# Gated cross-attention, then a top-two mixture of experts plus shared expert

A Trainium2 kernel in raw Bass, and a series of changes to it. Each change is traced through the code, then its result is given.

The kernel runs each engine's program in its own block, and explicit semaphores order the engines. The attention phase takes 16 batches of 256 tokens through a software pipeline: `iterations` unrolls the edge steps and loops over the middle ones, and `Batch` gives each stage its batch number and its slot out of three. Tokens are then sorted by expert through scattered rows in `xs_d`, and a table in `tab` gives each expert's first tile of 128 rows and the tile after its last. The expert phase walks the routed tiles, stored to `ys_d` through the single buffer `y_s`, then 32 shared tiles, whose results `combine` merges with two gathered rows per token using buffers that alternate by tile parity. The float32 operands of the projections and the expert products are split into high and low parts, and each product is summed from three matmuls in PSUM.

## The inputs

The reference program's inputs, by name, type and shape:

~~~text
x: float32 [16, 256, 256]
ctx_1024: float32 [16, 256, 256]
g_xattn: float32 [1]
g_ffn: float32 [1]
L0_xattn_Wq: float32 [256, 256]
L0_xattn_bq: float32 [256]
L0_xattn_Wk: float32 [256, 256]
L0_xattn_bk: float32 [256]
L0_xattn_Wv: float32 [256, 256]
L0_xattn_bv: float32 [256]
L0_xattn_Wo: float32 [256, 256]
L0_xattn_bo: float32 [256]
L0_ffn_w_router: float32 [256, 8]
L0_ffn_w1: float32 [8, 256, 512]
L0_ffn_w3: float32 [8, 256, 512]
L0_ffn_w2: float32 [8, 512, 256]
L0_ffn_ws1: float32 [256, 512]
L0_ffn_ws3: float32 [256, 512]
L0_ffn_ws2: float32 [512, 256]
~~~

## The kernel

This version passes the check below. Parts that the changes do not touch are left out, as marked.

~~~python
from contextlib import ExitStack
import numpy as np
import concourse.bass as bass
from concourse import mybir
F32 = mybir.dt.float32
F32R = mybir.dt.float32r
I32 = mybir.dt.int32
U32 = mybir.dt.uint32
ALU = mybir.AluOpType
ACT = mybir.ActivationFunctionType
AX = mybir.AxisListType.X
P = 128
NB, L, E = 16, 256, 256
H, D = 16, 16
NX, HID = 8, 512
TC = L // P
EC = E // P
FC = HID // P
NTOK = NB * L
R = 3
PVW = 32
REG = NTOK + 2 * P
NT = (2 * NTOK) // P + 2 * NX
WSZ = 2 * EC * HID + FC * E
W3O, W2O = EC * HID, 2 * EC * HID
NST = NTOK // P
C_ID, C_UP, C_ONE, C_MROW = 0, P, 2 * P, 3 * P
C_EB = C_MROW + H
C_TRI = C_EB + NX
C_THR = C_TRI + NX * NX
NTHR = NTOK // P + 1
C_TI = C_THR + NTHR
C_MH = C_TI + NT
CW = C_MH + 1
T_ROW, T_B, T_E, T_Z = 0, NT, NT + NX, NT + 2 * NX
T_P = T_Z + NX
T_L3, T_L1 = T_P + NX, T_P + NX + 1
TW = T_L1 + 1
def constants():
# ... lines 40 to 47 left out
    c[:, C_THR:C_THR + NTHR] = np.arange(NTHR) * P
    c[:, C_TI:C_TI + NT] = np.arange(NT)
    c[:, C_MH] = -0.5
    return c
def moved(e, sem, value):
    if isinstance(value, int) and value <= 0:
        return
    e.wait_ge(sem, value)
class Batch:
    def __init__(self, j, c):
        self.b = 3 * j + c if not isinstance(j, int) else 3 * j + c
        self.slot = c % R
        self.turn = j + c // R
    def n(self, per=1, k=0):
        return self.b * per + k
def build(nc, x, ctxT, gates, wT, bqk, bvo, wr, wall, cst, out):
    with ExitStack() as keep:
        def sem(name):
            return keep.enter_context(nc.semaphore(name))
        def sb(stack, name, shape, dt=F32):
            return stack.enter_context(nc.sbuf_tensor(name, shape, dt))
        qk_d = nc.dram_tensor("qk_d", (R, 8, P, L), F32, kind="Internal").ap()
        xs_d = nc.dram_tensor("xs_d", (NX * REG, E), F32, kind="Internal").ap()
        ys_d = nc.dram_tensor("ys_d", (NT * P, E), F32, kind="Internal").ap()
        xn2_d = nc.dram_tensor("xn2_d", (NTOK, E), F32, kind="Internal").ap()
        x2_d = nc.dram_tensor("x2_d", (NTOK, E), F32, kind="Internal").ap()
        wts_d = nc.dram_tensor("wts_d", (NTOK, 2), F32, kind="Internal").ap()
        idx_d = nc.dram_tensor("idx_d", (NTOK, 2), I32, kind="Internal").ap()
        K = sb(keep, "consts", [P, CW])
# ... lines 77 to 175 left out
        bank = [keep.enter_context(nc.psum_tensor(f"bank{i}", [P, 512], F32)) for i in range(8)]
# ... lines 177 to 190 left out
        ss_ps = sem("ss_ps"); exp_ok = sem("exp_ok"); pv_ps = sem("pv_ps"); ot_ok = sem("ot_ok")
        oq_ps = sem("oq_ps"); o_ok = sem("o_ok"); oT_ps = sem("oT_ps"); oTh_ok = sem("oTh_ok")
        oTl_ok = sem("oTl_ok"); op_ps = sem("op_ps"); xb_ok = sem("xb_ok")
        x2_ok = sem("x2_ok"); xn2_ok = sem("xn2_ok"); row_st = sem("row_st")
        xn2T_ps = sem("xn2T_ps"); xn2T_ok = sem("xn2T_ok"); lg_ps = sem("lg_ps"); lgd_ok = sem("lgd_ok")
        ex_ok = sem("ex_ok"); oh_ok = sem("oh_ok"); rk_ps = sem("rk_ps"); slot_ok = sem("slot_ok")
        wts_st = sem("wts_st"); sc_done = sem("sc_done"); acc_ok = sem("acc_ok")
        chain = sem("chain")
        cnt_ps = sem("cnt_ps"); tab_ok = sem("tab_ok"); z_done = sem("z_done"); ys_zero = sem("ys_zero"); idx_ok = sem("idx_ok"); idx_st = sem("idx_st")
        w_in = sem("w_in"); w_used = sem("w_used"); w_ok = sem("w_ok")
        xg_in = sem("xg_in"); xt_ps = sem("xt_ps"); xh_ok = sem("xh_ok"); xl_ok = sem("xl_ok")
        h1_ps = sem("h1_ps"); h3_ps = sem("h3_ps"); sg_ok = sem("sg_ok"); g_ok = sem("g_ok")
        gT_ps = sem("gT_ps"); gh_ok = sem("gh_ok"); gl_ok = sem("gl_ok"); w2_ps = sem("w2_ps")
        y_ok = sem("y_ok"); y_st = sem("y_st"); ysh_ok = sem("ysh_ok")
        mg_in = [sem(f"mg_in{i}") for i in range(2)]; yg_in = [sem(f"yg_in{i}") for i in range(2)]
        spare_ok = sem("spare_ok"); cmb_ok = sem("cmb_ok"); o_st = [sem(f"o_st{i}") for i in range(2)]
        block = keep.enter_context(nc.Block())
        def iterations(e, one):
            for i in range(-3, 1):
                one(0, i)
            with e.Fori(0, 4) as j:
                for c in range(1, 4):
                    one(j, c)
            for i in range(13, NB + 1):
                one(0, i)
        def stage(j, c, ahead):
            if isinstance(j, int) and not 0 <= 3 * j + c + ahead < NB:
                return None
            return Batch(j, c + ahead)
        @block.sync
        def _(sp):
            sp.dma_start(K[:, :], cst).then_inc(k_in, 16)
            sp.dma_start(gt[:, :], gates).then_inc(k_in, 16)
# ... lines 224 to 228 left out
            def load_x(n):
                moved(sp, xn_ok, n.n())
                sp.dma_start(x_s[:, :, :], x[bass.ds(n.b, 1)].rearrange("b (t p) d -> p (b t) d", p=P)).then_inc(x_in, 16)
            for w in range(4):
                moved(sp, wt_used, w)
                sp.dma_start(wt_raw[:, :, :], wT[w]).then_inc(wt_in, 16)
            def one(j, c):
                A, B, C, X, S = (stage(j, c, k) for k in (2, 1, 0, 3, -1))
                if X:
                    load_x(X)
                if A:
                    moved(sp, ch_ok, A.n())
                    moved(sp, cl_ok, A.n())
                    sp.dma_start(c_s[:, :, :], ctxT[bass.ds(A.b, 1)].rearrange("b (c p) t -> p (b c) t", p=P)).then_inc(c_in, 16)
                if S:
                    sp.wait_ge(x2_ok, S.n(1, 1))
                    sp.dma_start(x2_d[bass.ds(S.n(L), L), :].rearrange("(t p) d -> p t d", p=P), x2_s[:, :, :]).then_inc(row_st, 16)
                    sp.wait_ge(xn2_ok, S.n(1, 1))
                    sp.dma_start(xn2_d[bass.ds(S.n(L), L), :].rearrange("(t p) d -> p t d", p=P), xn2_s[:, :, :]).then_inc(row_st, 16)
                if C:
                    sp.dma_start(ys_d[bass.ds(C.n(NT * P // NB), NT * P // NB), :].rearrange("(t p) d -> p t d", p=P), zero[:, :, :]).then_inc(ys_zero, 16)
                    moved(sp, x2_ok, C.n())
                    sp.dma_start(xr_s[:, :, :], x[bass.ds(C.b, 1)].rearrange("b (t p) d -> p (b t) d", p=P)).then_inc(xr_in, 16)
                if A:
                    moved(sp, ss_ps, A.n(H, -(R - 1) * H))
                    for s in (qh_ok, ql_ok, kh_ok, kl_ok):
                        sp.wait_ge(s, A.n(1, 1))
                    sp.dma_start(qk_d[A.slot].rearrange("c p t -> p c t"), qk_s[:, :, :].bitcast(F32)).then_inc(qk_st, 16)
                    sp.wait_ge(qk_st, A.n(16, 16))
                    for side, terms in ((0, (0, 1, 0)), (1, (0, 0, 1))):
                        for par in range(2):
                            for term, half in enumerate(terms):
                                c8 = 4 * side + 2 * half
                                rows = qk_d[A.slot, c8:c8 + 2].rearrange("c p t -> (c p) t")
                                rows = rows.rearrange("(s q d) t -> q d s t", q=2, d=D)[par]
                                r0 = 64 * par + D * term
                                dst = (q4[A.slot][r0:r0 + D, :, :] if side == 0
                                       else k4[A.slot][r0:r0 + D, par:H:2, :])
                                sp.dma_start(dst.bitcast(F32), rows).then_inc(stk[A.slot], 16)
                if S:
                    sp.wait_ge(slot_ok, S.n(1, 1))
                    sp.dma_start(wts_d[bass.ds(S.n(L), L), :].rearrange("(t p) d -> p t d", p=P), wts[:, :, :]).then_inc(wts_st, 16)
                if B:
                    sp.wait_ge(mT_ok, B.n(1, 1))
                    for par in range(2):
                        sp.dma_start(q4[B.slot][P - 2 + par:P - 1 + par, :, :].bitcast(F32), mT[8 * par:8 * par + 8, :].bitcast(F32)).then_inc(mrow, 16)
            iterations(sp, one)
            sp.wait_ge(tab_ok, 1)
            sp.wait_ge(sc_done, NB * 64)
            for k in range(NX):
                z = sp.value_load(tab[0:1, T_Z + k:T_Z + k + 1], min_val=0, max_val=NX * REG - 2 * P)
                sp.dma_start(xs_d[bass.ds(z, 2 * P), :].rearrange("(t p) d -> p t d", p=P), zero[:, 0:2, :]).then_inc(z_done, 16)
            sp.wait_ge(z_done, 16 * NX)
            sp.wait_ge(ys_zero, NB * 16)
            total = sp.value_load(tab[0:1, T_E + NX - 1:T_E + NX], min_val=2 * NX, max_val=NT)
            def tile_row(u):
                return sp.value_load(tab[0:1, bass.ds(u, 1)], min_val=0, max_val=NX * REG - P)
            def load_routed(u):
                r = tile_row(u)
                moved(sp, xt_ps, u)
                sp.dma_start(xg[:, :], xs_d[bass.ds(r, P), :]).then_inc(xg_in, 16)
            def load_shared(k):
                sp.wait_ge(xt_ps, total + k)
                sp.dma_start(xg[:, :], xn2_d[bass.ds(k * P, P), :]).then_inc(xg_in, 16)
            def store_y(u):
                sp.wait_ge(y_ok, u + 1)
                sp.dma_start(ys_d[bass.ds(u * P, P), :], y_s[:, :]).then_inc(y_st, 16)
            for u in range(3):
                load_routed(u)
            sp.wait_ge(idx_ok, 1)
            sp.dma_start(idx_d.rearrange("(t p) k -> p t k", p=P), gidx[:, :, :]).then_inc(idx_st, 16)
            with sp.Fori(3, total) as u:
                load_routed(u)
                store_y(u - 3)
            sp.wait_ge(row_st, NB * 32)
            last3 = sp.value_load(tab[0:1, T_L3:T_L3 + 1], min_val=2 * NX - 3, max_val=NT - 3)
            for k in range(3):
                load_shared(k)
# ... lines 307 to 310 left out
        def _(pe):
            def three(out, lhs, rhs, n, first=True, last=True):
                r = None
                for k in range(n):
                    (ah, al), (bh, bl) = lhs(k), rhs(k)
                    pe.matmul(out, ah, bh, start=first and k == 0, stop=False)
                    pe.matmul(out, al, bh, start=False, stop=False)
                    r = pe.matmul(out, ah, bl, start=False, stop=last and k == n - 1)
                return r
# ... lines 320 to 322 left out
            def one(j, c):
                A, B, C, S = (stage(j, c, k) for k in (2, 1, 0, -1))
# ... lines 325 to 343 left out
                def values(g):
                    if C:
                        pe.wait_ge(exp_ok, C.n(H, 4 * g + 4))
                        moved(pe, ot_ok, C.n(4, g - 1))
                        for kc in range(TC):
                            for i in range(4):
                                h = 4 * g + i
                                r = pe.matmul(OT[g % 2][PVW * i:PVW * (i + 1), 0:L], v_s[C.slot][:, kc, h, :],
                                              pT[:, h % 8, kc * L:(kc + 1) * L], start=kc == 0, stop=kc == TC - 1)
                        r.then_inc(pv_ps, 1)
                def transposes(bnk, src, done):
                    for ic in range(EC):
                        for t in range(TC):
                            r = pe.transpose(bnk[:, ic * L + t * P:ic * L + (t + 1) * P],
                                             src[:, t, ic * P:(ic + 1) * P], ident)
                    r.then_inc(done, 1)
                def project(bnk, w, src_h, src_l, done):
                    for oc in range(EC):
                        r = three(bnk[:, oc * L:(oc + 1) * L],
                                  lambda k: (wt_h[:, w, k, oc * P:(oc + 1) * P], wt_l[:, w, k, oc * P:(oc + 1) * P]),
                                  lambda k: (src_h[:, k, :], src_l[:, k, :]), EC)
                    r.then_inc(done, 1)
                def project_rows(bnk, w, src_h, src_l, done):
                    for t in range(TC):
                        r = three(bnk[:, t * E:(t + 1) * E],
                                  lambda k: (src_h[:, k, t * P:(t + 1) * P], src_l[:, k, t * P:(t + 1) * P]),
                                  lambda k: (wt_h[:, w, k, :], wt_l[:, w, k, :]), EC)
                    r.then_inc(done, 1)
# ... lines 372 to 430 left out
            iterations(pe, one)
            pe.wait_ge(acc_ok, NB)
            pe.matmul(T1[:, 0:NX], K[:, C_ONE:C_ONE + P], acc[:, :], start=True, stop=True).then_inc(cnt_ps, 1)
            pe.wait_ge(tab_ok, 1)
            def transpose_x(u):
                pe.wait_ge(xg_in, u * 16 + 16)
                moved(pe, xl_ok, u)
                for k in range(EC):
                    r = pe.transpose(psX[:, k * P:(k + 1) * P], xg[:, k * P:(k + 1) * P], ident)
                r.then_inc(xt_ps, 1)
            def up(u, p):
                pe.wait_ge(xl_ok, u + 1)
                moved(pe, g_ok, u)
                for ps, off, done in ((psH1, 0, h1_ps), (psH3, W3O, h3_ps)):
                    three(ps[:, :], lambda k: (xg_h[:, k, :], xg_l[:, k, :]),
                          lambda k: (w_h[p][:, off + k * HID:off + (k + 1) * HID],
                                     w_l[p][:, off + k * HID:off + (k + 1) * HID]), EC).then_inc(done, 1)
            def down(u, p):
                pe.wait_ge(gl_ok, u + 1)
                moved(pe, y_ok, u)
                three(psY[:, 0:E], lambda k: (gT_h[:, k, :], gT_l[:, k, :]),
                      lambda k: (w_h[p][:, W2O + k * E:W2O + (k + 1) * E],
                                 w_l[p][:, W2O + k * E:W2O + (k + 1) * E]), FC).then_inc(w2_ps, 1)
            def transpose_g(u):
                pe.wait_ge(g_ok, u + 1)
                moved(pe, gl_ok, u)
                for k in range(FC):
                    r = pe.transpose(psG[:, k * P:(k + 1) * P], gg[:, k * P:(k + 1) * P], ident)
                r.then_inc(gT_ps, 1)
            def tile(u, p, before, last=None, after=True):
                up(u, p)
                if before is not None:
                    down(u - 1 if last is None else last, before)
                if after:
                    transpose_x(u + 1)
                transpose_g(u)
            def expert(k, p, before):
                tb = pe.value_load(tab[0:1, bass.ds(k + T_B, 1)], min_val=0, max_val=NT - 2)
                te = pe.value_load(tab[0:1, bass.ds(k + T_E, 1)], min_val=2, max_val=NT)
                last = pe.value_load(tab[0:1, bass.ds(k + T_P, 1)], min_val=0, max_val=NT - 3)
                pe.wait_ge(w_ok, k + 1)
                tile(tb, p, before, last)
                with pe.Fori(tb + 1, te) as u:
                    tile(u, p, p)
            transpose_x(0)
            expert(0, 0, None)
            with pe.Fori(0, (NX - 2) // 2) as kk:
                expert(2 * kk + 1, 1, 0)
                expert(2 * kk + 2, 0, 1)
            expert(NX - 1, 1, 0)
            total = pe.value_load(tab[0:1, T_E + NX - 1:T_E + NX], min_val=2 * NX, max_val=NT)
            last = pe.value_load(tab[0:1, T_L1:T_L1 + 1], min_val=2 * NX - 1, max_val=NT - 1)
            pe.wait_ge(w_ok, NX + 1)
            tile(total, 0, 1, last)
            with pe.Fori(1, NST - 1) as k:
                tile(total + k, 0, 0)
            tile(total + (NST - 1), 0, 0, after=False)
            down(total + (NST - 1), 0)
        @block.scalar
        def _(act):
            act.wait_ge(k_in, 96)
            act.activation(gate[:, :], gt[:, :], ACT.Tanh).then_inc(gate_ok, 1)
            for w in range(4):
                act.wait_ge(wt_in, 16 * (w + 1))
                act.activation(wt_h[:, w, :, :], wt_raw[:, :, :], ACT.Copy).then_inc(wt_ok, 1)
            def one(j, c):
                A, B, C, S = (stage(j, c, k) for k in (2, 1, 0, -1))
                def probs(h):
                    if C:
                        act.wait_ge(ss_ps, C.n(H, h + 1))
                        moved(act, pv_ps, C.n(4, h // 4 - 1))
                        act.activation(pT[:, h % 8, :], SS[h % 2][:, :], ACT.Exp, scale=D ** -0.5).then_inc(exp_ok, 1)
                def head_out(g):
                    if C:
                        act.wait_ge(pv_ps, C.n(4, g + 1))
                        moved(act, oq_ps, C.n(2, 0))
                        act.activation(oT_s[:, g, :], OT[g % 2][:, 0:L], ACT.Copy).then_inc(ot_ok, 1)
                for h in range(H):
                    probs(h)
                    if h in (6, 10, 14):
                        head_out((h - 6) // 4)
                    if h == 2 and A:
                        act.wait_ge(xnT_ps, A.n(1, 1))
                        moved(act, q_ps, A.n())
                        act.activation(xnT_h[:, :, :], T0[:, :].rearrange("p (c t) -> p c t", c=EC), ACT.Copy).then_inc(xnTh_ok, 1)
                    if h == 3 and A:
                        act.wait_ge(c_in, A.n(16, 16))
                        moved(act, v_ps, A.n())
                        act.activation(c_h[:, :, :], c_s[:, :, :], ACT.Copy).then_inc(ch_ok, 1)
                    if h == 4 and S:
                        act.wait_ge(xn2T_ps, S.n(1, 1))
                        moved(act, lg_ps, S.n())
                        act.activation(xn2T[:, :, :], T1[:, :].rearrange("p (c t) -> p c t", c=EC), ACT.Copy).then_inc(xn2T_ok, 1)
                    if h in (6, 8) and A:
                        ps, done, ok, bnk, side = ((q_ps, None, qh_ok, T0, 0), (k_ps, None, kh_ok, T1, 1))[h == 8]
                        act.wait_ge(ps, A.n(1, 1))
                        moved(act, qk_st, A.n(16))
                        for oc in range(EC):
                            r = act.activation(qk_s[:, 4 * side + oc, :], bnk[:, oc * L:(oc + 1) * L], ACT.Identity,
                                               bias=bqk_s[:, 2 * side + oc:2 * side + oc + 1])
                        r.then_inc(ok, 1)
                    if h == 11 and S:
                        act.wait_ge(lgd_ok, S.n(1, 1))
                        act.activation(ex[:, :, :], lgd[:, :, :], ACT.Exp).then_inc(ex_ok, 1)
                if B:
                    act.wait_ge(mT_ps, B.n(1, 1))
                    moved(act, mrow, B.n(32))
                    act.activation(mT[:, :], T1[0:H, 0:L], ACT.Copy, scale=-1.0).then_inc(mT_ok, 1)
                head_out(3)
                if C:
                    act.wait_ge(oT_ps, C.n(1, 1))
                    moved(act, op_ps, C.n())
                    act.activation(oT_h[:, :, :], T0[:, :].rearrange("p (c t) -> p c t", c=EC), ACT.Copy).then_inc(oTh_ok, 1)
# ... lines 544 to 546 left out
            def x_high(u):
                act.wait_ge(xt_ps, u + 1)
                moved(act, h3_ps, u)
                act.activation(xg_h[:, :, :], psX[:, 0:E].rearrange("p (c t) -> p c t", c=EC), ACT.Copy).then_inc(xh_ok, 1)
            def silu(u):
                act.wait_ge(h1_ps, u + 1)
                moved(act, g_ok, u)
                act.activation(sg[:, :], psH1[:, :], ACT.Silu).then_inc(sg_ok, 1)
            def g_high(u):
                act.wait_ge(gT_ps, u + 1)
                moved(act, w2_ps, u)
                act.activation(gT_h[:, :, :], psG[:, :].rearrange("p (c t) -> p c t", c=FC), ACT.Copy).then_inc(gh_ok, 1)
            def y_routed(u):
                act.wait_ge(w2_ps, u + 1)
                moved(act, y_st, u * 16)
                act.activation(y_s[:, :], psY[:, 0:E], ACT.Copy).then_inc(y_ok, 1)
            def y_shared(k, p):
                act.wait_ge(w2_ps, total + k + 1)
                moved(act, cmb_ok, k)
                act.activation(ysh[p][:, :], psY[:, 0:E], ACT.Copy).then_inc(y_ok, 1)
            def store_out(k, p):
                act.wait_ge(cmb_ok, k + 2)
                act.dma_start(out[bass.ds(k * P, P), :], o_o[p][:, :]).then_inc(o_st[p], 16)
            def load_parts(k, p):
                moved(act, cmb_ok, k)
                act.dma_start(ig[p][:, :], idx_d[bass.ds(k * P, P), :]).then_inc(mg_in[p], 16)
                act.dma_start(wg[p][:, :], wts_d[bass.ds(k * P, P), :]).then_inc(mg_in[p], 16)
                act.dma_start(x2g[p][:, :], x2_d[bass.ds(k * P, P), :]).then_inc(mg_in[p], 16)
            x_high(0)
            silu(0)
            x_high(1)
            g_high(0)
            with act.Fori(1, total) as u:
                silu(u)
                y_routed(u - 1)
                x_high(u + 1)
                g_high(u)
            act.wait_ge(row_st, NB * 32)
            act.wait_ge(wts_st, NB * 16)
            act.wait_ge(idx_st, 16)
            load_parts(0, 0)
            silu(total)
            y_routed(act.value_load(tab[0:1, T_L1:T_L1 + 1], min_val=2 * NX - 1, max_val=NT - 1))
            x_high(total + 1)
            g_high(total)
            load_parts(1, 1)
            def shared(k, p, after=True):
                u = total + k
                silu(u)
                y_shared(k - 1, 1 - p)
                if after:
                    x_high(u + 1)
                g_high(u)
                store_out(k - 1, 1 - p)
                if after:
                    load_parts(k + 1, 1 - p)
            with act.Fori(0, (NST - 2) // 2) as jj:
                shared(2 * jj + 1, 1)
                shared(2 * jj + 2, 0)
            shared(NST - 1, 1, after=False)
            y_shared(NST - 1, 1)
            store_out(NST - 1, 1)
            act.wait_ge(o_st[0], 16 * (NST // 2))
            act.wait_ge(o_st[1], 16 * (NST // 2))
        @block.vector
        def _(v):
            seen = {"base": 0, "k": 0, "j": None, "per": 0}
            def link(ins, apart=False):
                seen["k"] += 1
                ins.then_inc(chain, 1)
                at = seen["base"] + seen["k"]
                v.wait_ge(chain, at if seen["j"] is None else seen["j"] * seen["per"] + at)
                if apart:
                    v.memset(spare_v[:, :], 0.0)
            for i in range(R):
                v.memset(q4[i][:, :, :].bitcast(U32), 0)
                v.memset(k4[i][:, :, :].bitcast(U32), 0)
                link(v.memset(v_s[i][:, :, :, :], 0.0))
            v.memset(zero[:, :, :], 0.0)
            link(v.memset(acc[:, :], 0.0))
            v.engine_nop().then_inc(cmb_ok, 1)
            v.wait_ge(k_in, 96)
            for i in range(R):
                v.memset(v_s[i][:, :, :, D:D + 1], 1.0)
                r = v.tensor_copy(k4[i][96:128, :, :], K[96:128, C_MROW:C_MROW + H].unsqueeze(2).to_broadcast([32, H, L]))
            r.then_inc(cinit, 1)
            v.wait_ge(gate_ok, 1)
            link(v.tensor_scalar(gsc[:, 0:1], gate[:, 1:2], 1.0 / 3.0, None, ALU.mult))
            link(v.tensor_scalar(gsc[:, 1:2], gate[:, 1:2], 2.0 / 3.0, None, ALU.mult))
            v.tensor_scalar(gbo[:, :], gbo[:, :], gate[:, 0:1], None, ALU.mult).then_inc(gbo_ok, 1)
            for w in range(4):
                v.wait_ge(wt_ok, 2 * w + 1)
                v.tensor_tensor(wt_l[:, w, :, :], wt_raw[:, :, :], wt_h[:, w, :, :].bitcast(F32), ALU.subtract).then_inc(wt_ok, 1)
                v.wait_ge(wt_ok, 2 * w + 2)
                v.engine_nop().then_inc(wt_used, 1)
            def moments(src, st, mv, done):
                for t in range(TC):
                    r = v.bn_stats(st[:, t, :], src[:, t, :])
                link(r, apart=True)
                for t in range(TC):
                    r = v.bn_aggr(mv[:, t, :], st[:, t, :])
                link(r)
                v.tensor_scalar(mv[:, :, 1], mv[:, :, 1], 1e-5, None, ALU.add).then_inc(done, 1)
            def normalise(src, dst, mv, rs, done):
                for t in range(TC):
                    r = v.tensor_scalar(dst[:, t, :], src[:, t, :], mv[:, t, 0:1], rs[:, t:t + 1], ALU.subtract, ALU.mult)
                r.then_inc(done, 1)
            def low(dst, ps, high):
                return v.tensor_tensor(dst, ps, high.bitcast(F32), ALU.subtract)
            def one(j, c):
                Eb, A, B, C, S = (stage(j, c, k) for k in (3, 2, 1, 0, -1))
                def maximum(h):
                    if B:
                        v.wait_ge(sm_ps, B.n(H, h + 1))
                        moved(v, mT_ps, B.n())
                        v.tensor_reduce(mx[:, :, 8 * (h % 2) + h // 2], SM[h % 2][:, :].rearrange("p (t k) -> p t k", t=TC),
                                        AX, ALU.max).then_inc(mx_ok, 1)
                if S:
# ... lines 665 to 667 left out
                    v.scalar_tensor_tensor(x2_s[:, :, :], T1[:, :].rearrange("p (t d) -> p t d", t=TC), gate[:, 0:1],
                                           xr_s[:, :, :], ALU.mult, ALU.add).then_inc(x2_ok, 1)
                    v.wait_ge(x2_ok, S.n(1, 1))
                    moments(x2_s, bst2, bmv2, var2_ok)
                for h in range(H):
# ... lines 673 to 684 left out
                    if h in (7, 9) and A:
# ... lines 686 to 688 left out
                        for oc in range(EC):
                            r = v.scalar_tensor_tensor(qk_s[:, 4 * side + 2 + oc, :], bnk[:, oc * L:(oc + 1) * L],
                                                       bqk_s[:, 2 * side + oc:2 * side + oc + 1],
                                                       qk_s[:, 4 * side + oc, :].bitcast(F32), ALU.add, ALU.subtract)
                        r.then_inc((ql_ok, kl_ok)[side], 1)
                    if h == 10 and S:
                        v.wait_ge(lg_ps, S.n(1, 1))
                        moved(v, rk_ps, S.n())
                        moved(v, wts_st, S.n(16))
                        link(v.tensor_copy(lg[:, :, :], T0[:, 0:TC * NX].rearrange("p (t e) -> p t e", t=TC)))
                        link(v.tensor_reduce(lmx[:, :], lg[:, :, :], AX, ALU.max))
                        v.tensor_tensor(lgd[:, :, :], lg[:, :, :], lmx[:, :].unsqueeze(2).to_broadcast([P, TC, NX]),
                                        ALU.subtract).then_inc(lgd_ok, 1)
                        other = [lg[:, t, :].unsqueeze(1).to_broadcast([P, NX, NX]) for t in range(TC)]
                        own = [lg[:, t, :].unsqueeze(2).to_broadcast([P, NX, NX]) for t in range(TC)]
# ... lines 704 to 712 left out
                        link(v.tensor_scalar(oh[:, 1], rk[:, :, :], 1.0, None, ALU.is_equal))
                        v.tensor_tensor(msk[:, :, :], oh[:, 0], oh[:, 1], ALU.add).then_inc(oh_ok, 1)
                    if h == 12 and A:
                        v.wait_ge(v_ps, A.n(1, 1))
                        moved(v, pv_ps, A.n(4, -4 * (R - 1)))
                        v.tensor_tensor(v_s[A.slot][:, :, :, 0:D], T1[:, :].rearrange("p (t h d) -> p t h d", t=TC, h=H),
                                        bv_s[:, :].rearrange("p (h d) -> p h d", h=H).unsqueeze(1).to_broadcast([P, TC, H, D]),
                                        ALU.add).then_inc(v_ok, 1)
                    if h == 13 and S:
                        v.wait_ge(ex_ok, S.n(1, 1))
# ... lines 723 to 729 left out
                    if h == 14 and S:
# ... lines 731 to 739 left out
                        link(v.tensor_tensor(acc[:, :], acc[:, :], msk[:, 0, :], ALU.add))
                        v.tensor_tensor(acc[:, :], acc[:, :], msk[:, 1, :], ALU.add).then_inc(acc_ok, 1)
                    if h == 15 and Eb:
                        v.wait_ge(rstd1_ok, Eb.n(1, 1))
# ... lines 744 to 749 left out
                        heads = bnk[:, :].rearrange("p (h w) -> p h w", w=PVW)
                        link(v.reciprocal(rsum[:, qc, :], heads[:, :, D]))
                        v.tensor_tensor(o_s[:, qc, :].rearrange("p (h d) -> p h d", d=D), heads[:, :, 0:D],
                                        rsum[:, qc, :].unsqueeze(2).to_broadcast([P, H, D]), ALU.mult).then_inc(o_ok, 1)
                    v.wait_ge(oTh_ok, C.n(1, 1))
                    low(oT_l[:, :, :], T0[:, :].rearrange("p (c t) -> p c t", c=EC), oT_h[:, :, :]).then_inc(oTl_ok, 1)
            for i in range(-3, 1):
                one(0, i)
            seen.update(base=seen["base"] + seen["k"], k=0, per=LINKS_PER_LOOP)
            with v.Fori(0, 4) as j:
                seen["j"] = j
                for c in range(1, 4):
                    one(j, c)
            assert seen["k"] == LINKS_PER_LOOP, seen["k"]
            seen.update(base=seen["base"] + 4 * LINKS_PER_LOOP, k=0, j=None)
            for i in range(13, NB + 1):
                one(0, i)
            v.wait_ge(cnt_ps, 1)
            link(v.tensor_copy(cnt[:, :], T1[:, 0:NX]))
            link(v.tensor_tensor(tge[:, :, :], cnt[:, :].unsqueeze(2).to_broadcast([P, NX, NTHR]),
                                 K[:, C_THR:C_THR + NTHR].unsqueeze(1).to_broadcast([P, NX, NTHR]), ALU.is_gt))
            link(v.tensor_reduce(ntl[:, :], tge[:, :, :], AX, ALU.add))
            link(v.tensor_scalar(ntl[:, :], ntl[:, :], 2.0, None, ALU.max))
            link(v.tensor_copy(tend[:, 0:1], ntl[:, 0:1]))
            for k in range(1, NX):
                link(v.tensor_tensor(tend[:, k:k + 1], tend[:, k - 1:k], ntl[:, k:k + 1], ALU.add))
            v.tensor_copy(tabf[:, T_E:T_E + NX], tend[:, :])
            v.tensor_tensor(tabf[:, T_B:T_B + NX], tend[:, :], ntl[:, :], ALU.subtract)
# ... lines 778 to 788 left out
            link(v.tensor_scalar(tabf[:, T_P:T_P + NX], tabf[:, T_B:T_B + NX], -1.0, 0.0, ALU.add, ALU.max))
            v.tensor_copy(tab[0:1, :], tabf[0:1, :]).then_inc(tab_ok, 1)
            link(v.scalar_tensor_tensor(dlt[:, :], tabf[:, T_B:T_B + NX], float(P), K[:, C_EB:C_EB + NX], ALU.mult, ALU.subtract))
            link(v.tensor_copy(cnt[:, :], dlt[:, :]))
# ... lines 793 to 797 left out
            link(v.tensor_reduce(gf[:, :], gge[:, :, :], AX, ALU.add))
            v.tensor_tensor(gidx[:, :, :].rearrange("p t k -> p (t k)"), gf[:, :], flat, ALU.add).then_inc(idx_ok, 1)
            v.wait_ge(tab_ok, 1)
            total = v.value_load(tab[0:1, T_E + NX - 1:T_E + NX], min_val=2 * NX, max_val=NT)
            def x_low(u):
                v.wait_ge(xh_ok, u + 1)
                low(xg_l[:, :, :], psX[:, 0:E].rearrange("p (c t) -> p c t", c=EC), xg_h[:, :, :]).then_inc(xl_ok, 1)
            def gated(u):
                v.wait_ge(sg_ok, u + 1)
                v.wait_ge(h3_ps, u + 1)
                moved(v, gT_ps, u)
                v.tensor_tensor(gg[:, :], sg[:, :], psH3[:, :], ALU.mult).then_inc(g_ok, 1)
            def g_low(u):
                v.wait_ge(gh_ok, u + 1)
                low(gT_l[:, :, :], psG[:, :].rearrange("p (c t) -> p c t", c=FC), gT_h[:, :, :]).then_inc(gl_ok, 1)
            base = seen["base"] + seen["k"]
            def combine(k, p, turn):
                v.wait_ge(y_ok, total + k + 1)
                v.wait_ge(mg_in[p], turn * 48 + 48)
                v.wait_ge(yg_in[p], turn * 32 + 32)
                moved(v, o_st[p], turn * 16)
                v.scalar_tensor_tensor(yga[p][:, :], yga[p][:, :], wg[p][:, 0:1], x2g[p][:, :], ALU.mult, ALU.add).then_inc(chain, 1)
                v.wait_ge(chain, base + 2 * k + 1)
                v.scalar_tensor_tensor(ygb[p][:, :], ygb[p][:, :], wg[p][:, 1:2], yga[p][:, :], ALU.mult, ALU.add).then_inc(chain, 1)
                v.wait_ge(chain, base + 2 * k + 2)
                v.scalar_tensor_tensor(o_o[p][:, :], ysh[p][:, :], gsc[:, 0:1], ygb[p][:, :], ALU.mult, ALU.add).then_inc(cmb_ok, 1)
            x_low(0)
            gated(0)
            x_low(1)
            g_low(0)
            with v.Fori(1, total + 1) as u:
                gated(u)
                x_low(u + 1)
                g_low(u)
            with v.Fori(0, (NST - 2) // 2) as jj:
                for p in (1, 0):
                    k = 2 * jj + (2 - p)
                    gated(total + k)
                    x_low(total + k + 1)
                    g_low(total + k)
                    combine(k - 1, 1 - p, jj + (1 - p) * 0)
            k = NST - 1
            gated(total + k)
            g_low(total + k)
            combine(k - 1, 0, (k - 1) // 2)
            combine(k, 1, k // 2)
        @block.gpsimd
        def _(po):
            def load_w(k):
                moved(po, w_ok, k)
                po.dma_start(wraw[:, :], wall[k]).then_inc(w_in, 16)
            def cut(k, p, tiles=None):
                po.wait_ge(w_in, 16 * (k + 1))
                if tiles is not None:
                    po.wait_ge(w2_ps, tiles)
                po.tensor_copy(w_h[p][:, :], wraw[:, :]).then_inc(w_used, 1)
                po.wait_ge(w_used, k + 1)
                po.tensor_tensor(w_l[p][:, :], wraw[:, :], w_h[p][:, :].bitcast(F32), ALU.subtract).then_inc(w_ok, 1)
            def carry(n):
                po.wait_ge(spare_ok, n + 1)
                po.tensor_tensor(spare_p[:, 1:2], spare_p[:, 0:1], spare_p[:, 0:1], ALU.add).then_inc(spare_ok, 1)
            po.memset(spare_p[:, :], 0.0).then_inc(spare_ok, 1)
            po.wait_ge(spare_ok, 1)
            load_w(0)
            po.wait_ge(gbo_ok, 1)
            def one(j, c):
                Eb, A, C, S = (stage(j, c, k) for k in (3, 2, 0, -1))
                def root(mv, rs, asked, b, done):
                    po.wait_ge(asked, b.n(1, 1))
                    po.tensor_tensor(rs[:, :], mv[:, :, 1], K[:, C_MH:C_MH + 1].to_broadcast([P, TC]), ALU.pow).then_inc(done, 1)
                if S:
                    root(bmv2, rstd2, var2_ok, S, rstd2_ok)
                if C:
                    po.wait_ge(xr_in, C.n(16, 16))
                    po.tensor_tensor(xr_s[:, :, :], xr_s[:, :, :], gbo[:, :].unsqueeze(1).to_broadcast([P, TC, E]), ALU.add).then_inc(xb_ok, 1)
                if A:
                    po.wait_ge(ch_ok, A.n(1, 1))
                    moved(po, v_ps, A.n())
                    po.tensor_tensor(c_l[:, :, :], c_s[:, :, :], c_h[:, :, :].bitcast(F32), ALU.subtract).then_inc(cl_ok, 1)
                if Eb:
                    root(bmv, rstd, var1_ok, Eb, rstd1_ok)
                if S:
                    po.wait_ge(slot_ok, S.n(1, 1))
                    carry(S.b)
                    for t in range(TC):
                        for k in range(2):
                            po.indirect_dma_start(
                                out=xs_d, out_offset=bass.IndirectOffsetOnAxis(ap=slot_i[:, t, k:k + 1].bitcast(U32), axis=0),
                                in_=xn2_s[:, t, :], in_offset=None).then_inc(sc_done, 16)
                if isinstance(j, int) and c == 0:
                    cut(0, 0)
                    load_w(1)
            iterations(po, one)
            po.wait_ge(tab_ok, 1)
            cut(1, 1)
            load_w(2)
            for k in range(2, NX + 1):
                te = po.value_load(tab[0:1, T_E + k - 2:T_E + k - 1], min_val=2, max_val=NT)
                cut(k, k % 2, te)
                if k < NX:
                    load_w(k + 1)
            total = po.value_load(tab[0:1, T_E + NX - 1:T_E + NX], min_val=2 * NX, max_val=NT)
            with po.Fori(0, NST // 2) as jj:
                for p in range(2):
                    po.wait_ge(y_st, total * 16)
                    po.wait_ge(mg_in[p], jj * 48 + 48)
                    carry(2 * jj + (NB + p))
                    for k, dst in enumerate((yga, ygb)):
                        po.indirect_dma_start(
                            out=dst[p][:, :], out_offset=None, in_=ys_d,
                            in_offset=bass.IndirectOffsetOnAxis(ap=ig[p][:, k:k + 1].bitcast(U32), axis=0)).then_inc(yg_in[p], 16)
LINKS_PER_LOOP = 3 * 20
def kernel(**inputs):
    import numpy as _np
    import concourse.bacc as _bacc
    from concourse import mybir as _mybir
    from concourse.bass_utils import run_bass_kernel_spmd as _run
    a = {k: _np.asarray(v) for k, v in inputs.items()}
    P_ = 128
    def chunks(w):
        return w.reshape(-1, P_, w.shape[-1]).transpose(1, 0, 2)
    def rows(v):
        return _np.broadcast_to(v[None, :], (P_, v.shape[0]))
# ... lines 921 to 937 left out
    args = [nc.dram_tensor(k, v.shape, _mybir.dt.from_np(v.dtype), kind="ExternalInput").ap() for k, v in arrays.items()]
    o = nc.dram_tensor("out", (NTOK, E), _mybir.dt.float32, kind="ExternalOutput").ap()
# ... lines 940 to 943 left out
~~~

## The check

Each version is built for the chip and then run in the instruction-level simulator with its race detector on. The run must end, and the outputs must be finite and agree with the reference within bounds. A version can fail by a data race (a PSUM bank conflict among them), a semaphore race, a deadlock, NaN or inf, wrong values, a read of memory that it has not written, or a refusal by the build. The simulator fills memory that was never written with NaN and refuses most reads of bytes that still belong to an earlier tile.

## Change 1, to the kernel above

~~~diff
--- before.py
+++ after.py
@@ -291,7 +291,7 @@
                 sp.wait_ge(xt_ps, total + k)
                 sp.dma_start(xg[:, :], xn2_d[bass.ds(k * P, P), :]).then_inc(xg_in, 16)
             def store_y(u):
-                sp.wait_ge(y_ok, u + 1)
+                sp.wait_ge(y_ok, u + 2)
                 sp.dma_start(ys_d[bass.ds(u * P, P), :], y_s[:, :]).then_inc(y_st, 16)
             for u in range(3):
                 load_routed(u)
@@ -447,7 +447,7 @@
                                      w_l[p][:, off + k * HID:off + (k + 1) * HID]), EC).then_inc(done, 1)
             def down(u, p):
                 pe.wait_ge(gl_ok, u + 1)
-                moved(pe, y_ok, u)
+                pe.wait_ge(y_ok, u + 1)
                 three(psY[:, 0:E], lambda k: (gT_h[:, k, :], gT_l[:, k, :]),
                       lambda k: (w_h[p][:, W2O + k * E:W2O + (k + 1) * E],
                                  w_l[p][:, W2O + k * E:W2O + (k + 1) * E]), FC).then_inc(w2_ps, 1)
~~~

The change raises `store_y`'s wait on `y_ok` from `u + 1` to `u + 2`, and replaces `moved(pe, y_ok, u)` in `down` with an unconditional wait for `u + 1`. Two things are to be checked: whether the increments that `store_y` waits for can all arrive while `y_routed` waits on `y_st`, and whether `y_ok` can reach 1 before the first `down` increments `w2_ps`.

`y_routed(u)` runs `moved(act, y_st, u * 16)` before it writes `y_s` and adds one to `y_ok`. After the change `store_y(0)` waits for `y_ok` at 2, so it needs `y_routed(1)`. `y_routed(1)` waits for `y_st` at 16, which the DMA of `store_y(0)` brings. Store 0 and write 1 wait for each other, which is a fault by itself.

The second wait is met earlier. `ntl` is raised to at least 2, so the loop in `expert(0, 0, None)` enters `tile(1, 0, 0)`, which runs `up(1, 0)` and then `down(0, 0)`. That `down` waits for `y_ok` at 1, and `y_ok` starts at 0. Its first increment belongs to `y_routed(0)`, which waits for `w2_ps` at 1. The last matmul of `down(0, 0)` brings `w2_ps` to 1. Both counts stay at 0.

The rest stops behind them: `x_high(2)` follows `y_routed(0)`, so `x_low(2)` lacks `xh_ok` 3. `transpose_x(2)` follows `down(0, 0)`, so `load_routed(3)` lacks `xt_ps` 3.

Verdict: it deadlocks.

Result: the version deadlocked.

~~~text
DeadlockException: Deadlock detected!
simulate(): machine quiescent with 33 timeline(s) still parked — deadlock:
  core 0 I-2645: parked on DeviceAcquire { device: Engine { engine: PE, component: WAIT_STAGE }, role: OTHER, parts: DeviceParts { mask: 65535, mode: 0 } }
  core 0 I-2645: parked on SemWait { wait: SyncWait { sync_type: semaphore, id: 184, ant_name: Some("y_ok"), wait_mode: sem_ge_reg, wait_value: None, wait_reg: Some("PE_PE_expert_fori_2622_i_snap_2625") }, receive_overhead_ns: 29 }
  core 0 I-2646: parked on DeviceAcquire { device: Engine { engine: PE, component: WAIT_STAGE }, role: OTHER, parts: DeviceParts { mask: 65535, mode: 0 } }
  core 0 I-2647: parked on DeviceAcquire { device: Engine { engine: PE, component: WAIT_STAGE }, role: OTHER, parts: DeviceParts { mask: 65535, mode: 0 } }
[cut]
~~~

## Change 2, to the kernel above

~~~diff
--- before.py
+++ after.py
@@ -194,7 +194,7 @@
         x2_ok = sem("x2_ok"); xn2_ok = sem("xn2_ok"); row_st = sem("row_st")
         xn2T_ps = sem("xn2T_ps"); xn2T_ok = sem("xn2T_ok"); lg_ps = sem("lg_ps"); lgd_ok = sem("lgd_ok")
         ex_ok = sem("ex_ok"); oh_ok = sem("oh_ok"); rk_ps = sem("rk_ps"); slot_ok = sem("slot_ok")
-        wts_st = sem("wts_st"); sc_done = sem("sc_done"); acc_ok = sem("acc_ok")
+        meta_st = sem("meta_st"); sc_done = sem("sc_done"); acc_ok = sem("acc_ok")
         chain = sem("chain")
         cnt_ps = sem("cnt_ps"); tab_ok = sem("tab_ok"); z_done = sem("z_done"); ys_zero = sem("ys_zero"); idx_ok = sem("idx_ok"); idx_st = sem("idx_st")
         w_in = sem("w_in"); w_used = sem("w_used"); w_ok = sem("w_ok")
@@ -267,7 +267,7 @@
                                 sp.dma_start(dst.bitcast(F32), rows).then_inc(stk[A.slot], 16)
                 if S:
                     sp.wait_ge(slot_ok, S.n(1, 1))
-                    sp.dma_start(wts_d[bass.ds(S.n(L), L), :].rearrange("(t p) d -> p t d", p=P), wts[:, :, :]).then_inc(wts_st, 16)
+                    sp.dma_start(wts_d[bass.ds(S.n(L), L), :].rearrange("(t p) d -> p t d", p=P), wts[:, :, :]).then_inc(meta_st, 16)
                 if B:
                     sp.wait_ge(mT_ok, B.n(1, 1))
                     for par in range(2):
@@ -567,7 +567,7 @@
             def store_out(k, p):
                 act.wait_ge(cmb_ok, k + 2)
                 act.dma_start(out[bass.ds(k * P, P), :], o_o[p][:, :]).then_inc(o_st[p], 16)
-            def load_parts(k, p):
+            def load_meta(k, p):
                 moved(act, cmb_ok, k)
                 act.dma_start(ig[p][:, :], idx_d[bass.ds(k * P, P), :]).then_inc(mg_in[p], 16)
                 act.dma_start(wg[p][:, :], wts_d[bass.ds(k * P, P), :]).then_inc(mg_in[p], 16)
@@ -582,14 +582,14 @@
                 x_high(u + 1)
                 g_high(u)
             act.wait_ge(row_st, NB * 32)
-            act.wait_ge(wts_st, NB * 16)
+            act.wait_ge(meta_st, NB * 16)
             act.wait_ge(idx_st, 16)
-            load_parts(0, 0)
+            load_meta(0, 0)
             silu(total)
             y_routed(act.value_load(tab[0:1, T_L1:T_L1 + 1], min_val=2 * NX - 1, max_val=NT - 1))
             x_high(total + 1)
             g_high(total)
-            load_parts(1, 1)
+            load_meta(1, 1)
             def shared(k, p, after=True):
                 u = total + k
                 silu(u)
@@ -599,7 +599,7 @@
                 g_high(u)
                 store_out(k - 1, 1 - p)
                 if after:
-                    load_parts(k + 1, 1 - p)
+                    load_meta(k + 1, 1 - p)
             with act.Fori(0, (NST - 2) // 2) as jj:
                 shared(2 * jj + 1, 1)
                 shared(2 * jj + 2, 0)
@@ -694,7 +694,7 @@
                     if h == 10 and S:
                         v.wait_ge(lg_ps, S.n(1, 1))
                         moved(v, rk_ps, S.n())
-                        moved(v, wts_st, S.n(16))
+                        moved(v, meta_st, S.n(16))
                         link(v.tensor_copy(lg[:, :, :], T0[:, 0:TC * NX].rearrange("p (t e) -> p t e", t=TC)))
                         link(v.tensor_reduce(lmx[:, :], lg[:, :, :], AX, ALU.max))
                         v.tensor_tensor(lgd[:, :, :], lg[:, :, :], lmx[:, :].unsqueeze(2).to_broadcast([P, TC, NX]),
@@ -853,9 +853,8 @@
                 po.tensor_copy(w_h[p][:, :], wraw[:, :]).then_inc(w_used, 1)
                 po.wait_ge(w_used, k + 1)
                 po.tensor_tensor(w_l[p][:, :], wraw[:, :], w_h[p][:, :].bitcast(F32), ALU.subtract).then_inc(w_ok, 1)
-            def carry(n):
-                po.wait_ge(spare_ok, n + 1)
-                po.tensor_tensor(spare_p[:, 1:2], spare_p[:, 0:1], spare_p[:, 0:1], ALU.add).then_inc(spare_ok, 1)
+            def carry():
+                po.tensor_tensor(spare_p[:, 1:2], spare_p[:, 0:1], spare_p[:, 0:1], ALU.add)
             po.memset(spare_p[:, :], 0.0).then_inc(spare_ok, 1)
             po.wait_ge(spare_ok, 1)
             load_w(0)
@@ -878,7 +877,7 @@
                     root(bmv, rstd, var1_ok, Eb, rstd1_ok)
                 if S:
                     po.wait_ge(slot_ok, S.n(1, 1))
-                    carry(S.b)
+                    carry()
                     for t in range(TC):
                         for k in range(2):
                             po.indirect_dma_start(
@@ -901,7 +900,7 @@
                 for p in range(2):
                     po.wait_ge(y_st, total * 16)
                     po.wait_ge(mg_in[p], jj * 48 + 48)
-                    carry(2 * jj + (NB + p))
+                    carry()
                     for k, dst in enumerate((yga, ygb)):
                         po.indirect_dma_start(
                             out=dst[p][:, :], out_offset=None, in_=ys_d,
~~~

The change renames `wts_st` to `meta_st` and `load_parts` to `load_meta`, and drops the wait on `spare_ok` and its increment from `carry`. Two things are to be checked: whether `meta_st` receives every increment and wait that `wts_st` had, and whether successive writes of `spare_p[:, 1:2]` by `carry` are ordered without `spare_ok`.

`meta_st` is declared in the place of `wts_st`. The store of `wts` adds 16 in each of 16 batches, which makes 256, the scalar engine's `NB * 16`. The vector engine's `moved(v, meta_st, S.n(16))` takes the new name too, and so do the definition and the three calls of `load_meta`. The rename keeps every count.

In the last gpsimd loop each `p` calls `carry()`, which writes `spare_p[:, 1:2]` and increments nothing. On the first trip, between the write for `p` 0 and the write for `p` 1 stand two gathers, a wait for the same `total * 16` on `y_st`, and a wait for `mg_in[1]` at 48. The DMAs of `load_meta(1, 1)` raise `mg_in[1]`. They follow `g_high(total)`, hence the tensor engine's wait for `w_ok` at 9, hence the last `cut`. That `cut` precedes the first of these two writes, so the second write is not ordered behind the first.

On the chip each core serves its own 16 partitions and takes the next instruction after its share, as the GPSIMD page of the Trainium skill states, and both writes store 0.0. Only the race detector's rule is broken.

Verdict: it fails with a data race.

Result: the version failed with a data race.

~~~text
RaceCondition: Single-core race (core 0)
WRITE(spare_p) without proper synchronization with prior op WRITE(spare_p) which is Pool instruction #178, but this WRITE is only synchronized with Pool instructions through #177.
Prior Instruction I-6198 :  PL TensorTensor wait:S[mg_in0]>=R[Pool_tmp_6195] out=[dt.float32@spare_p_set+1:[[2, 128], [1, 1]]] in=[dt.float32@spare_p_set:[[2, 128], [1, 1]], dt.float32@spare_p_set:[[2, 128], [1, 1]]] op=AluOpType.add 
Current Instruction I-6207 :  PL TensorTensor wait:S[mg_in1]>=R[Pool_tmp_6195] out=[dt.float32@spare_p_set+1:[[2, 128], [1, 1]]] in=[dt.float32@spare_p_set:[[2, 128], [1, 1]], dt.float32@spare_p_set:[[2, 128], [1, 1]]] op=AluOpType.add 
~~~

## Change 3, to the kernel above

~~~diff
--- before.py
+++ after.py
@@ -18,6 +18,7 @@
 FC = HID // P
 NTOK = NB * L
 R = 3
+LOOP0, TRIPS = 2, 3
 PVW = 32
 REG = NTOK + 2 * P
 NT = (2 * NTOK) // P + 2 * NX
@@ -291,7 +292,7 @@
                 sp.wait_ge(xt_ps, total + k)
                 sp.dma_start(xg[:, :], xn2_d[bass.ds(k * P, P), :]).then_inc(xg_in, 16)
             def store_y(u):
-                sp.wait_ge(y_ok, u + 1)
+                sp.wait_ge(y_ok, u + 2)
                 sp.dma_start(ys_d[bass.ds(u * P, P), :], y_s[:, :]).then_inc(y_st, 16)
             for u in range(3):
                 load_routed(u)
@@ -447,7 +448,7 @@
                                      w_l[p][:, off + k * HID:off + (k + 1) * HID]), EC).then_inc(done, 1)
             def down(u, p):
                 pe.wait_ge(gl_ok, u + 1)
-                moved(pe, y_ok, u)
+                pe.wait_ge(y_ok, u + 1)
                 three(psY[:, 0:E], lambda k: (gT_h[:, k, :], gT_l[:, k, :]),
                       lambda k: (w_h[p][:, W2O + k * E:W2O + (k + 1) * E],
                                  w_l[p][:, W2O + k * E:W2O + (k + 1) * E]), FC).then_inc(w2_ps, 1)
@@ -465,9 +466,11 @@
                     transpose_x(u + 1)
                 transpose_g(u)
             def expert(k, p, before):
-                tb = pe.value_load(tab[0:1, bass.ds(k + T_B, 1)], min_val=0, max_val=NT - 2)
                 te = pe.value_load(tab[0:1, bass.ds(k + T_E, 1)], min_val=2, max_val=NT)
-                last = pe.value_load(tab[0:1, bass.ds(k + T_P, 1)], min_val=0, max_val=NT - 3)
+                tb, last = 0, None
+                if before is not None:
+                    tb = pe.value_load(tab[0:1, bass.ds(k + T_B, 1)], min_val=2, max_val=NT - 2)
+                    last = pe.value_load(tab[0:1, bass.ds(k + T_P, 1)], min_val=1, max_val=NT - 3)
                 pe.wait_ge(w_ok, k + 1)
                 tile(tb, p, before, last)
                 with pe.Fori(tb + 1, te) as u:
@@ -489,6 +492,7 @@
         @block.scalar
         def _(act):
             act.wait_ge(k_in, 96)
+            act.sem_inc(y_ok, 1)
             act.activation(gate[:, :], gt[:, :], ACT.Tanh).then_inc(gate_ok, 1)
             for w in range(4):
                 act.wait_ge(wt_in, 16 * (w + 1))
@@ -562,13 +566,13 @@
                 act.activation(y_s[:, :], psY[:, 0:E], ACT.Copy).then_inc(y_ok, 1)
             def y_shared(k, p):
                 act.wait_ge(w2_ps, total + k + 1)
-                moved(act, cmb_ok, k)
+                moved(act, cmb_ok, k - 1)
                 act.activation(ysh[p][:, :], psY[:, 0:E], ACT.Copy).then_inc(y_ok, 1)
             def store_out(k, p):
-                act.wait_ge(cmb_ok, k + 2)
+                act.wait_ge(cmb_ok, k + 1)
                 act.dma_start(out[bass.ds(k * P, P), :], o_o[p][:, :]).then_inc(o_st[p], 16)
             def load_parts(k, p):
-                moved(act, cmb_ok, k)
+                moved(act, cmb_ok, k - 1)
                 act.dma_start(ig[p][:, :], idx_d[bass.ds(k * P, P), :]).then_inc(mg_in[p], 16)
                 act.dma_start(wg[p][:, :], wts_d[bass.ds(k * P, P), :]).then_inc(mg_in[p], 16)
                 act.dma_start(x2g[p][:, :], x2_d[bass.ds(k * P, P), :]).then_inc(mg_in[p], 16)
@@ -576,11 +580,14 @@
             silu(0)
             x_high(1)
             g_high(0)
-            with act.Fori(1, total) as u:
+            def routed(u):
                 silu(u)
                 y_routed(u - 1)
                 x_high(u + 1)
                 g_high(u)
+            routed(1)
+            with act.Fori(2, total) as u:
+                routed(u)
             act.wait_ge(row_st, NB * 32)
             act.wait_ge(wts_st, NB * 16)
             act.wait_ge(idx_st, 16)
@@ -600,7 +607,9 @@
                 store_out(k - 1, 1 - p)
                 if after:
                     load_parts(k + 1, 1 - p)
-            with act.Fori(0, (NST - 2) // 2) as jj:
+            shared(1, 1)
+            shared(2, 0)
+            with act.Fori(1, (NST - 2) // 2) as jj:
                 shared(2 * jj + 1, 1)
                 shared(2 * jj + 2, 0)
             shared(NST - 1, 1, after=False)
@@ -624,7 +633,6 @@
                 link(v.memset(v_s[i][:, :, :, :], 0.0))
             v.memset(zero[:, :, :], 0.0)
             link(v.memset(acc[:, :], 0.0))
-            v.engine_nop().then_inc(cmb_ok, 1)
             v.wait_ge(k_in, 96)
             for i in range(R):
                 v.memset(v_s[i][:, :, :, D:D + 1], 1.0)
@@ -753,16 +761,16 @@
                                         rsum[:, qc, :].unsqueeze(2).to_broadcast([P, H, D]), ALU.mult).then_inc(o_ok, 1)
                     v.wait_ge(oTh_ok, C.n(1, 1))
                     low(oT_l[:, :, :], T0[:, :].rearrange("p (c t) -> p c t", c=EC), oT_h[:, :, :]).then_inc(oTl_ok, 1)
-            for i in range(-3, 1):
+            for i in range(-R, LOOP0):
                 one(0, i)
             seen.update(base=seen["base"] + seen["k"], k=0, per=LINKS_PER_LOOP)
-            with v.Fori(0, 4) as j:
+            with v.Fori(0, TRIPS) as j:
                 seen["j"] = j
-                for c in range(1, 4):
+                for c in range(LOOP0, LOOP0 + R):
                     one(j, c)
             assert seen["k"] == LINKS_PER_LOOP, seen["k"]
-            seen.update(base=seen["base"] + 4 * LINKS_PER_LOOP, k=0, j=None)
-            for i in range(13, NB + 1):
+            seen.update(base=seen["base"] + TRIPS * LINKS_PER_LOOP, k=0, j=None)
+            for i in range(LOOP0 + R * TRIPS, NB + 1):
                 one(0, i)
             v.wait_ge(cnt_ps, 1)
             link(v.tensor_copy(cnt[:, :], T1[:, 0:NX]))
@@ -812,7 +820,7 @@
                 low(gT_l[:, :, :], psG[:, :].rearrange("p (c t) -> p c t", c=FC), gT_h[:, :, :]).then_inc(gl_ok, 1)
             base = seen["base"] + seen["k"]
             def combine(k, p, turn):
-                v.wait_ge(y_ok, total + k + 1)
+                v.wait_ge(y_ok, total + k + 2)
                 v.wait_ge(mg_in[p], turn * 48 + 48)
                 v.wait_ge(yg_in[p], turn * 32 + 32)
                 moved(v, o_st[p], turn * 16)
@@ -829,13 +837,17 @@
                 gated(u)
                 x_low(u + 1)
                 g_low(u)
-            with v.Fori(0, (NST - 2) // 2) as jj:
-                for p in (1, 0):
-                    k = 2 * jj + (2 - p)
-                    gated(total + k)
-                    x_low(total + k + 1)
-                    g_low(total + k)
-                    combine(k - 1, 1 - p, jj + (1 - p) * 0)
+            def shared(jj, p):
+                k = 2 * jj + (2 - p)
+                gated(total + k)
+                x_low(total + k + 1)
+                g_low(total + k)
+                combine(k - 1, 1 - p, jj)
+            shared(0, 1)
+            shared(0, 0)
+            with v.Fori(1, (NST - 2) // 2) as jj:
+                shared(jj, 1)
+                shared(jj, 0)
             k = NST - 1
             gated(total + k)
             g_low(total + k)
~~~

The change starts `y_ok` at one and `cmb_ok` at zero, shifts their waits, peels scalar and vector loops, specialises expert 0, and moves the vector engine's batch loop to `LOOP0` and `TRIPS`. Two things are to be checked: whether every wait on `y_ok` and `cmb_ok` still names the same event, and whether the vector engine's batches, slots and `chain` counts still match the engines using `iterations`.

`act.sem_inc(y_ok, 1)` marks no write, so after n writes `y_ok` is n + 1. `store_y` at `u + 2` needs u + 1 writes, `down` at `u + 1` needs u, and `combine` needs `total + k + 1`, the former events; `down(0, 0)` passes on the initial one. `cmb_ok` now counts combines alone: `store_out` at `k + 1` needs `combine` k, and `y_shared` and `load_parts` at `k - 1` need `combine` k - 2, which used the same buffer. For k = 0 and 1 these are integers -1 and 0, which `moved` drops.

`routed(1)` and its loop cover 1 to `total - 1`. Both shared loops cover 1, 2, then 3 to 30. Expert 0's `T_B` entry is `tend` minus `ntl`, 0; later experts begin at 2 or more, within the new bounds.

The vector engine takes steps -3 to 1, 2 to 10 and 11 to 16, the same 20 as `iterations`. `3 * j + c` and `c % R` give equal batches and slots. Loop stages name batches 1 to 13, so every trip has three full steps and 60 links, and `base` grows by 180.

Verdict: it passes the check.

Result: the version passed the check.

## Change 4, on top of change 3

~~~diff
--- before.py
+++ after.py
@@ -56,7 +56,7 @@
     e.wait_ge(sem, value)
 class Batch:
     def __init__(self, j, c):
-        self.b = 3 * j + c if not isinstance(j, int) else 3 * j + c
+        self.b = R * j + c
         self.slot = c % R
         self.turn = j + c // R
     def n(self, per=1, k=0):
@@ -292,7 +292,7 @@
                 sp.wait_ge(xt_ps, total + k)
                 sp.dma_start(xg[:, :], xn2_d[bass.ds(k * P, P), :]).then_inc(xg_in, 16)
             def store_y(u):
-                sp.wait_ge(y_ok, u + 2)
+                sp.wait_ge(y_ok, u + 1)
                 sp.dma_start(ys_d[bass.ds(u * P, P), :], y_s[:, :]).then_inc(y_st, 16)
             for u in range(3):
                 load_routed(u)
@@ -448,7 +448,7 @@
                                      w_l[p][:, off + k * HID:off + (k + 1) * HID]), EC).then_inc(done, 1)
             def down(u, p):
                 pe.wait_ge(gl_ok, u + 1)
-                pe.wait_ge(y_ok, u + 1)
+                moved(pe, y_ok, u)
                 three(psY[:, 0:E], lambda k: (gT_h[:, k, :], gT_l[:, k, :]),
                       lambda k: (w_h[p][:, W2O + k * E:W2O + (k + 1) * E],
                                  w_l[p][:, W2O + k * E:W2O + (k + 1) * E]), FC).then_inc(w2_ps, 1)
~~~

The change writes `Batch.b` as `R * j + c`, and returns the waits on `y_ok` in `store_y` and `down` to `u + 1` and `moved(pe, y_ok, u)`. Two things are to be checked: whether `Batch.b` is the same number for every `j` and `c`, and whether these waits, with `act.sem_inc(y_ok, 1)` in place, still imply that `y_s` is written and `psY` is read.

`R` is 3, and both arms of the removed conditional read `3 * j + c`. `R * j + c` is the same number for every `j` and `c`, so `Batch.b` is unchanged.

In the version it starts from, `act.sem_inc(y_ok, 1)` makes `y_ok` one more than the number of writes. `down(u, p)` on `moved(pe, y_ok, u)` now asks for u - 1 copies out of `psY`. Its `gl_ok` wait at `u + 1` still reaches `g_high(u)`, which stands behind `y_routed(u - 1)` on the scalar engine, a strict FIFO by the PSUM page of the Trainium skill.

`store_y(0)` has no such cover. It waits for `y_ok` at 1, which the `sem_inc` alone supplies. Ahead of it on the sync queue, `load_routed(3)` waits for `xt_ps` at 3, from `transpose_x(2)`. That follows `down(0, 0)`, which needs `gl_ok` at 1 and thereby `g_high(0)`. On the scalar engine `silu(1)` and then `y_routed(0)` come after `g_high(0)`. The DMA therefore reads `y_s` with nothing ordering it behind the write in `y_routed(0)`, which is a data race.

Verdict: it fails with a data race.

Result: the version failed with a data race.

~~~text
RaceCondition: Single-core race (core 0)
READ(y_s) without proper synchronization with prior op WRITE(y_s) which is Activation instruction #491, but this READ is only synchronized with Activation instructions through #489. The current op is SDMA packets on HWDGE queue of SP (qSPDynamicHW) engines 0,1,2,3,4,5,6,7,8,9,10,11,12,13,14,15 (#375 on engine 0).
Prior Instruction I-4043 : ACT Activation wait:S[w2_ps]>=1 out=[dt.float32@y_s_set:[[256, 128], [1, 256]]] in=[dt.float32@bank2_set:[[512, 128], [1, 256]], 0, 1, 0] func=ActivationFunctionType.Copy  update:S[y_ok]++1
[cut]
~~~

## Change 5, on top of change 3

~~~diff
--- before.py
+++ after.py
@@ -56,7 +56,7 @@
     e.wait_ge(sem, value)
 class Batch:
     def __init__(self, j, c):
-        self.b = 3 * j + c if not isinstance(j, int) else 3 * j + c
+        self.b = R * j + c
         self.slot = c % R
         self.turn = j + c // R
     def n(self, per=1, k=0):
@@ -207,15 +207,15 @@
         spare_ok = sem("spare_ok"); cmb_ok = sem("cmb_ok"); o_st = [sem(f"o_st{i}") for i in range(2)]
         block = keep.enter_context(nc.Block())
         def iterations(e, one):
-            for i in range(-3, 1):
+            for i in range(-R, LOOP0):
                 one(0, i)
-            with e.Fori(0, 4) as j:
-                for c in range(1, 4):
+            with e.Fori(0, TRIPS) as j:
+                for c in range(LOOP0, LOOP0 + R):
                     one(j, c)
-            for i in range(13, NB + 1):
+            for i in range(LOOP0 + R * TRIPS, NB + 1):
                 one(0, i)
         def stage(j, c, ahead):
-            if isinstance(j, int) and not 0 <= 3 * j + c + ahead < NB:
+            if isinstance(j, int) and not 0 <= R * j + c + ahead < NB:
                 return None
             return Batch(j, c + ahead)
         @block.sync
@@ -466,11 +466,9 @@
                     transpose_x(u + 1)
                 transpose_g(u)
             def expert(k, p, before):
+                tb = pe.value_load(tab[0:1, bass.ds(k + T_B, 1)], min_val=0, max_val=NT - 2)
                 te = pe.value_load(tab[0:1, bass.ds(k + T_E, 1)], min_val=2, max_val=NT)
-                tb, last = 0, None
-                if before is not None:
-                    tb = pe.value_load(tab[0:1, bass.ds(k + T_B, 1)], min_val=2, max_val=NT - 2)
-                    last = pe.value_load(tab[0:1, bass.ds(k + T_P, 1)], min_val=1, max_val=NT - 3)
+                last = pe.value_load(tab[0:1, bass.ds(k + T_P, 1)], min_val=0, max_val=NT - 3)
                 pe.wait_ge(w_ok, k + 1)
                 tile(tb, p, before, last)
                 with pe.Fori(tb + 1, te) as u:
~~~

The change makes `iterations`, `stage` and `Batch` use `R`, `LOOP0` and `TRIPS`, and has `expert` load `tb` and `last` from `tab` for every expert again. Two things are to be checked: whether each engine using `iterations` still visits every batch once with the right slot and wait values, and whether the values loaded for expert 0 lie within their bounds and leave its tiles unchanged.

With `R` 3, `LOOP0` 2 and `TRIPS` 3, `iterations` takes steps -3 to 1, then 2 to 10 in three trips, then 11 to 16: 20 steps, each once, the split the vector engine already walks. `R * j + c` gives the batch, and since a trip adds 3, `c % R` is its slot in every trip. For a register `j`, `stage` always returns a batch; offsets -1 to 3 name batches 1 to 13, all real. The printed batch waits come from `b`, through `n()` or, in `carry(S.b)`, directly: `A.n(H, -(R - 1) * H)` asks 32 at step 2, where A is batch 4. `turn`, which is `j + c // R`, equals `b // 3` under either split. The gpsimd branch on integer `j` and `c == 0` is true at step 0 alone, so `cut(0, 0)` runs once.

`tend` column 0 copies `ntl` column 0, so expert 0 loads `tb` as 0, and its `T_P` entry is max(-1, 0) = 0. The bounds are 0 to 78 and 0 to 77. `before` is `None`, so `last` goes unused; the `moved` waits for 0 pass at once, and the loop starts at 1. Later experts hold two tiles or more, so `tb` stays between 2 and 78.

Verdict: it passes the check.

Result: the version passed the check.
